# A change to a kernel

A Trainium2 kernel in raw Bass. Each change is traced through the code before it is run; then its result is given, and at the end why.

## The inputs

From the reference program:

~~~python
kernel_name = 'mk_adaln_ffn_d2_seqx_r4_f29fa9'
~~~

The reference program's inputs, by name, type and shape:

~~~text
x: float32 [8, 256, 1024]
condB_thresholds: float32 [8]
condB_deltas: float32 [8]
condB_zeropoints: float32 [8]
itok_B_0_2: int32 [8]
L0_ffn_router_w: float32 [4, 1024]
L0_ffn_A: float32 [4, 16, 1024]
L0_ffn_B: float32 [4, 1024, 16]
L1_cond_W: float32 [1024, 1024]
L1_cond_lora_A: float32 [5, 1024, 32]
L1_cond_lora_B_w: float32 [1024, 32]
L1_ffn_gate: float32 [8, 16]
L1_ffn_kernel: float32 [1024, 1024]
L1_ffn_bias: float32 [1024]
L1_ffn_lora_A: float32 [16, 32, 1024]
L1_ffn_lora_B: float32 [16, 1024, 32]
L1_ffn_lora_A_shared: float32 [32, 1024]
L1_ffn_lora_B_shared: float32 [1024, 32]
~~~

## The kernel

This version passes the check below. Parts that the changes do not touch are left out, as marked.

~~~python
import numpy as np
import concourse.bass as bass
from concourse import mybir
F32 = mybir.dt.float32
F32R = mybir.dt.float32r
I16 = mybir.dt.int16
I32 = mybir.dt.int32
U8 = mybir.dt.uint8
ALU = mybir.AluOpType
ACT = mybir.ActivationFunctionType
AX = mybir.AxisListType.X
P = 128
BATCH = 8
TOK = 256
TT = TOK // P
D = 1024
KT = D // P
G = 8
E, R0 = 4, 16
ER = E * R0
RT = ER + E
R = 32
NL = 16
RG = P // NL
NG = R // RG
LAB = 5
HALF = D // 2
HALVES = 2
STEPS = HALVES * KT
BG = P // R
# ... lines 31 to 33 left out
KPARTS = 4
WARM, WARMUPS = 256, 7
LORA0 = 4.0
LORA1 = 0.5
def build(nc, a, out_t, itok):
    arena = [(nc.sbuf_base + 31) // 32 * 32]
    def place(name, shape, dt, at=None, after=0):
        size = int(np.prod(shape[1:])) * mybir.dt.size(dt)
        size = (size + 31) // 32 * 32
        if at is None:
            at = arena[0]
            arena[0] += size
        t = nc.alloc_sbuf_tensor_at(name, shape, dt, offset=at + after)
        return t[:], at
    p_hi, _ = place("p_hi", [P, HALVES, KT, HALF], F32R)
# ... lines 49 to 55 stand in the diff
    xq, _ = place("xq", [P, 2, KT, TOK], F32)
    xs, xs_at = place("xs", [P, KT, TOK], F32)
    ost, ost_at = place("ost", [P, TT, D], F32)
    x_hi, x_hi_at = place("x_hi", [P, 2, KT, TOK], F32R)
    x_lo, x_lo_at = place("x_lo", [P, 2, KT, TOK], F32R)
    ub, ub_at = place("ub", [P, 2, KT, 2 * R], F32)
# ... lines 62 to 68 stand in the diff
    zt, zt_at = place("zt", [P, ZSLOTS, TOK], F32)
    ident, _ = place("ident", [P, P], F32R)
    ones, _ = place("ones", [P, P], F32R)
    small, _ = place("small", [P, 3 * G + BATCH + RG], F32)
    par = small[:, 0:3 * G].rearrange("p (a g) -> p a g", a=3)
    gate_rep, gsel = small[:, 3 * G:3 * G + BATCH], small[:, 3 * G + BATCH:]
    thr, _ = place("thr", [P, G], F32)
    inv, _ = place("inv", [P, G], F32)
    shift, _ = place("shift", [P, G], F32)
    unshift, _ = place("unshift", [P, G], F32)
    width, _ = place("width", [P, G], F32)
    before, _ = place("before", [P, TT, E, E], F32)
    lg, _ = place("lg", [P, TT, E], F32)
    beats, _ = place("beats", [P, TT, E, E], F32)
    ties, _ = place("ties", [P, TT, E, E], F32)
    rank, _ = place("rank", [P, TT, E], F32)
    best, _ = place("best", [P, TT], F32)
    gap, _ = place("gap", [P, TT, E], F32)
    expo, _ = place("expo", [P, TT, E], F32)
    gates, _ = place("gates", [P, TT, E], F32)
    total, _ = place("total", [P, TT], F32)
    itok_sb, _ = place("itok_sb", [1, BATCH], I32)
    gmix, _ = place("gmix", [P, RG, BATCH], F32)
    la, _ = place("la", [P, NG, D], F32, p_hi_at)
    lb, _ = place("lb", [P, NG, D], F32, p_lo_at)
    kst, _ = place("kst", [P, KT, HALF], F32, p_hi_at, half_bytes)
    aefft, _ = place("aefft", [P, KT, BATCH * R], F32, p_lo_at, half_bytes)
    alt, _ = place("alt", [P, BATCH // BG, D], F32, p_lo_at, half_bytes + KT * BATCH * R * 4)
    kp_hi, _ = place("kp_hi", [P, KT, HALF], F32R, x_hi_at)
    kp_lo, _ = place("kp_lo", [P, KT, HALF], F32R, x_lo_at)
    bias_raw, _ = place("bias_raw", [P, D], F32, ab_at)
    bias, _ = place("bias", [P, D], F32R, ab_at, D * 4)
# ... lines 101 to 103 left out
    wst = [place(f"wst{i}", [P, KT, P], F32, at)[0] for i, at in enumerate((ub_at, bet_at))]
    ident_raw, _ = place("ident_raw", [P, P], F32, zt_at)
    tst, _ = place("tst", [P, 2, D], F32, tb_at)
    warm, _ = place("warm", [P, WARM], F32, tb_at)
    bw, _ = place("bw", [P, KT, P], F32, xs_at, 2 * w_bytes)
    bwp, _ = place("bwp", [P, KT * 2 * R + R], F32R)
    bwp_k = bwp[:, 0:KT * 2 * R].rearrange("p (k c) -> p k c", k=KT)
    bu, _ = place("bu", [P, 2, 2 * R], F32)
    cbd, _ = place("cbd", [P, BATCH // BG, P], F32, zt_at, TOK * 4)
    bdmask, _ = place("bdmask", [P, P], F32, zt_at, P * 4)
    betp, _ = place("betp", [P, KT, 2 * ER], F32R, ost_at)
    assert arena[0] <= nc.sbuf_usable_end, (arena[0], nc.sbuf_usable_end)
    t_dram = nc.dram_tensor("t_dram", (R, BATCH, D), F32).ap()
    u_dram = nc.dram_tensor("u_dram", (BATCH, P, KT, R), F32).ap()
    bank = [nc.alloc_psum_tensor(f"bank{i}", [P, HALF], F32)[:] for i in range(8)]
# ... lines 119 to 126 stand in the diff
        sem(n) for n in ("bdmask_in", "ident_in", "before_in", "ab_in", "bw_in", "itok_in", "alt_in", "ra_in"))
    lb_in = [sem(f"lb_in{g}") for g in range(NG)]
    xq_in = [sem("xq_in0"), sem("xq_in1")]
    k2_in, w_in, bet_in = sem("k2_in"), [sem("w_in0"), sem("w_in1")], sem("bet_in")
    bias_in, x_done = sem("bias_in"), sem("x_done")
    ones_made, bias_hi_made, bias_made, taken = sem("ones_made"), sem("bias_hi_made"), sem("bias_made"), sem("taken")
    lora_in = [sem(f"lora_in{g}") for g in range(NG)]
    small_in, warm_made = sem("small_in"), sem("warm_made")
    k_part_in = [sem(f"k_part_in{i}") for i in range(KPARTS)]
    ab_hi_made, ab_lo_made = sem("ab_hi_made"), sem("ab_lo_made")
    xs_in, z_read = sem("xs_in"), sem("z_read")
    u_stored = [sem("u_stored0"), sem("u_stored1")]
    ub_in = [sem("ub_in0"), sem("ub_in1")]
    tb_in = [sem("tb_in0"), sem("tb_in1")]
    t_stored = [sem(f"t_stored{g}") for g in range(NG)]
    x_first_in = sem("x_first_in")
    out_stored = [sem("out_stored0"), sem("out_stored1")]
    ident_made = sem("ident_made")
    tables, table_step, gmix_made = sem("tables"), sem("table_step"), sem("gmix_made")
    afull, afree, tfull = sem("afull"), sem("afree"), sem("tfull")
    cfull, cbd_made = sem("cfull"), sem("cbd_made")
    kp_read = sem("kp_read")
    vfull, v_lo_made, v_made, v_copied = sem("vfull"), sem("v_lo_made"), sem("v_made"), sem("v_copied")
    bwp_padded, bwp_hi_made, bwp_made = sem("bwp_padded"), sem("bwp_hi_made"), sem("bwp_made")
    t_made = sem("t_made")
    kfull, k_sum, kp_hi_made, kp_lo_made = sem("kfull"), sem("k_sum"), sem("kp_hi_made"), sem("kp_lo_made")
    w_hi_made, w_lo_made = sem("w_hi_made"), sem("w_lo_made")
    ufull, u_made = sem("ufull"), sem("u_made")
    ofull, p_hi_made, ofree = sem("ofull"), sem("p_hi_made"), sem("ofree")
    abs_made, levels_made, raised = sem("abs_made"), sem("levels_made"), sem("raised")
    valued, begun, masked, merged = sem("valued"), sem("begun"), sem("masked"), sem("merged")
    mid_made, gate_step, gap_made, exp_made = sem("mid_made"), sem("gate_step"), sem("gap_made"), sem("exp_made")
    gates_made = sem("gates_made")
    mg_made, mgt_full, mgt_made = sem("mg_made"), sem("mgt_full"), sem("mgt_made")
# ... lines 161 to 167 left out
    XK = KT // XPARTS
    RING = len(obank)
    CRING = len(cols)
    TILES = TT * HALVES
# ... lines 172 to 179 left out
    TAKEN += [0] * (SLOTS - len(TAKEN))
    starts = [AHEAD + sum(TAKEN[:i]) for i in range(SLOTS + 1)]
    GROUPS = [ORDER[starts[i]:starts[i + 1]] for i in range(SLOTS)] + [[]]
    DONE = [max([-1] + [i for i in range(SLOTS) if (c, G - 1) in GROUPS[i]]) for c in range(BATCH)]
    MID, RANK, EXP, GATE, TURN, OUT = {}, {}, {}, {}, {}, {}
    for c, d in enumerate(DONE):
        mid_at, rank_at, exp_at, gate_at, turn_at, out_at = LAGS[c]
        MID[d + mid_at], RANK[d + rank_at], EXP[d + exp_at], GATE[d + gate_at], TURN[d + turn_at] = c, c, c, c, c
        OUT[d + out_at if c < ZSLOTS else max(d + out_at, STEPS + (c - ZSLOTS + 1) * KT)] = c
    OUT = {c: at for at, c in OUT.items()}
    OUT_AT = OUT
# ... lines 191 to 196 stand in the diff
        return m if m < KT else m + 2
    def load_of(n):
        return n if n < KT else 2 * KT - 1 - n if n < KT + 2 else n - 2
    def tile_of(n):
        return n if n < KT else STEPS - 1 - n
    def side(n):
        return n % 2 if n < KT else (n + 1) % 2
    def former(m):
        return {KT: KT - 1, KT + 1: KT - 2}.get(m, m - 2)
    ZEND = [max(b * KT - 1, OUT_AT[b] - STEPS, 1) for b in range(BATCH)]
    CLOSE = [max(b * KT + 1, ZEND[b] + 1) for b in range(BATCH)]
# ... lines 208 to 214 left out
        HOMES.append([third, fourth, second, first])
    def acc(c):
        return HOMES[c][0]
    def turn(c, g):
        return HOMES[c][0 if g == 0 else 1 + (g - 1) % 3]
    def group(g):
        return slice(G - 1 - g, G - g)
    x_v, w_v, k_v = a["xt"], a["w"], a["k"]
    KO = KT // KPARTS
    with nc.allow_non_contiguous_dma(reason="rows of 1 KB and small constants"), nc.Block() as block:
        @block.gpsimd
# ... lines 226 to 232 stand in the diff
                pool.dma_start(xq[:, c % 2], x_v[c]).then_inc(xq_in[c % 2], 16)
            for c in range(1, BATCH):
                quant_input(c)
        @block.sync
        def _(sp):
            sp.dma_start(small, a["small"]).then_inc(small_in, 16)
# ... lines 239 to 270 stand in the diff
                sp.dma_start(ub[:, s, :, R:2 * R], a["al"][bass.ds(label[b], 1)].rearrange("o p k r -> p (o k) r")).then_inc(ub_in[s], 16)
            def rows(b):
                sp.dma_start(tb[0:R, b % 2], t_dram[:, b]).then_inc(tb_in[b % 2], 16)
            def u_store(i):
                sp.wait_ge(u_made, i + 1)
                sp.dma_start(u_dram[:, :, i].rearrange("b p r -> p b r"), ust[:, i % 2].rearrange("p (b r) -> p b r", b=BATCH)).then_inc(u_stored[i % 2], 16)
            for m in range(2, LOADS):
                n = step_of(m)
                sp.wait_ge(w_hi_made, former(m) + 1)
# ... lines 280 to 285 stand in the diff
                    table_rows(m - TLAG)
                if m == KT + 2:
                    for g in range(NG):
                        sp.wait_ge(t_stored[g], 16)
                    sp.wait_ge(kfull, HALVES * KT)
                    for s in range(2):
                        rows(s)
                    sp.dma_start(bias_raw, a["bias"]).then_inc(bias_in, 16)
            for s in range(2):
                sp.wait_ge(u_stored[s], 16 * KT // 2)
            sp.wait_ge(w_hi_made, LOADS - 1)
# ... lines 297 to 311 left out
            for b in range(BATCH):
                if b + 2 < BATCH:
                    xs_load(b + 2)
                for t in range(TT):
                    if b + 1 < BATCH:
                        sp.wait_ge(taken, b * TILES + (t + 1) * HALVES)
                        sp.dma_start(out_t[b, t], ost[:, t]).then_inc(out_stored[t], 16)
                    else:
                        for h in range(HALVES):
                            at = slice(h * HALF, (h + 1) * HALF)
                            sp.wait_ge(taken, b * TILES + t * HALVES + h + 1)
                            sp.dma_start(out_t[b, t, :, at], ost[:, t, at]).then_inc(out_stored[t], 16)
# ... lines 324 to 326 left out
            for t in range(TT):
                sp.wait_ge(out_stored[t], 16 * (BATCH - 1 + HALVES))
        @block.scalar
        def _(act):
            def magnitude(c):
                if c:
                    act.wait_ge(masked, c * (G - 1))
                nc.scalar.activation(absx, xq[:, c % 2], ACT.Abs).then_inc(abs_made, 1)
            def levels(c, g):
                if g == 0 and c == 0:
                    act.wait_ge(x_first_in, 16)
                elif g == 0:
                    act.wait_ge(xq_in[c % 2], 16 * ((c + 1) // 2))
                if c * G + g >= 2:
                    act.wait_ge(raised, c * G + g - 1)
# ... lines 342 to 347 stand in the diff
                    act.wait_ge(merged, c * (G - 1) + g - 3)
                elif c and g < 3:
                    act.wait_ge(merged, c * (G - 1) + g - 2)
                nc.scalar.activation(val[:, turn(c, g)], level[:, g % 2], ACT.Relu, bias=shift[:, group(g)],
                                     scale=par[:, 1, group(g)]).then_inc(raised, 1)
            def quant(c, g):
                if g + 1 < G:
                    levels(c, g + 1)
                elif c + 1 < BATCH:
                    levels(c + 1, 0)
                raise_levels(c, g)
                if c and g == 0:
                    magnitude(c)
            def weight_hi(m):
                n = step_of(m)
                act.wait_ge(w_in[side(n)], 16 * (m // 2 + 1))
                if n >= 2:
                    act.wait_ge(ofull, n - 1)
                nc.scalar.activation(w_hi[side(n)], wst[side(n)], ACT.Copy).then_inc(w_hi_made, 1)
            def kp_split(h):
                for o in range(KT):
                    if h == 0 and o == 4:
                        weight_hi(0)
                    act.wait_ge(k_sum, h * KT + o + 1)
                    if h == 1 and o < KT - 1:
                        act.wait_ge(kp_read, o + 1)
                    elif h == 1:
# ... lines 375 to 377 left out
                    nc.scalar.activation(kp_hi[:, o], kst[:, o], ACT.Copy).then_inc(kp_hi_made, 1)
            def v_lo_rows(h):
# ... lines 380 to 382 left out
                nc.scalar.activation(tb[R:2 * R, 0, h * HALF:(h + 1) * HALF], vbank[h][0:R], ACT.Copy, scale=LORA1).then_inc(v_lo_made, 1)
            def v_copy():
                act.wait_ge(v_made, HALVES)
                nc.scalar.activation(tb[R:2 * R, 1], tb[R:2 * R, 0], ACT.Copy).then_inc(v_copied, 1)
            def bwp_hi():
                act.wait_ge(bw_in, 16)
                nc.scalar.activation(bwp_k[:, :, R:2 * R], bw[:, :, 0:R], ACT.Copy).then_inc(bwp_hi_made, 1)
# ... lines 390 to 392 left out
            def gated_out(c):
# ... lines 394 to 396 left out
                nc.scalar.activation(zt[2 * R:P, c % ZSLOTS], mgbank[ER:2 * ER, 0:TOK], ACT.Copy).then_inc(mgt_made, 1)
            def x_part(c, p):
# ... lines 399 to 403 left out
                part = slice(p * XK, (p + 1) * XK)
                nc.scalar.activation(x_hi[:, c % 2, part], xs[:, part], ACT.Copy).then_inc(x_hi_made, 1)
            def bu_out(c):
# ... lines 407 to 409 left out
                nc.scalar.activation(bu[2 * R:P, c % 2], zbank[ER:2 * ER, TOK:TOK + 2 * R], ACT.Copy).then_inc(bu_made, 1)
            def bp_lo_out():
                for h in range(HALVES):
                    act.wait_ge(bpfull, h + 1)
                    for g in range(2, NG):
                        act.wait_ge(t_stored[g], 16)
                    nc.scalar.activation(tb[2 * R:P, 0, h * HALF:(h + 1) * HALF], sbank[h][0:ER], ACT.Copy).then_inc(bp_lo_made, 1)
            def bp_copy():
                act.wait_ge(bp_made, HALVES)
                nc.scalar.activation(tb[2 * R:P, 1], tb[2 * R:P, 0], ACT.Copy).then_inc(bp_copied, 1)
            def bias_hi():
                act.wait_ge(bias_in, 16)
                nc.scalar.activation(bias, bias_raw, ACT.Copy).then_inc(bias_hi_made, 1)
            def out_tile(n):
                c, (t, h) = n // TILES, divmod(n % TILES, HALVES)
                act.wait_ge(ofull, STEPS + n + 1)
                if c:
                    act.wait_ge(out_stored[t], 16 * c)
                nc.scalar.activation(ost[:, t, h * HALF:(h + 1) * HALF], cols[n % CRING], ACT.Copy).then_inc(taken, 1)
            def rows_out(n):
# ... lines 430 to 436 stand in the diff
                for i in range(2):
                    last = nc.scalar.activation(
                        aefft[:, 2 * m + i].rearrange("p (b g r) -> p b g r", b=BATCH, g=NG),
# ... lines 440 to 446 stand in the diff
            nc.scalar.activation(ident, ident_raw, ACT.Copy).then_inc(ident_made, 1)
            def u_out(n):
# ... lines 449 to 460 stand in the diff
            levels(0, 1)
            raise_levels(0, 1)
            levels(0, 2)
            def p_out(n):
                act.wait_ge(ofull, n + 1)
                h, i = n // KT, tile_of(n)
                nc.scalar.activation(p_hi[:, h, i], obank[n % RING], ACT.Copy).then_inc(p_hi_made, 1)
# ... lines 468 to 477 stand in the diff
                if n == KT - 1:
                    kp_split(1)
                if n - 1 in V_AT:
                    v_lo_rows(V_AT.index(n - 1))
                if n - 3 == V_AT[1]:
                    v_copy()
                if n == STEPS - 1:
                    act.wait_ge(ofull, STEPS - 1)
                    act.wait_ge(bet_in, 16)
                    nc.scalar.activation(betp, bet, ACT.Copy).then_inc(bet_hi_made, 1)
                if n in OUT:
# ... lines 489 to 505 left out
            for q in range(BATCH * KT + LAG + 1):
                b, j = divmod(q, KT)
                if q - 1 in ZEND:
# ... lines 509 to 512 left out
                    nc.scalar.activation(zt[0:2 * R, z % ZSLOTS], zbank[0:2 * R, 0:TOK], ACT.Copy).then_inc(zt_made, 1)
# ... lines 514 to 533 left out
        def _(dve):
            def value(c, g):
                dve.wait_ge(raised, c * G + g + 1)
                v = val[:, turn(c, g)]
                nc.vector.tensor_scalar(v, v, width[:, group(g)], unshift[:, group(g)], ALU.min, ALU.add).then_inc(valued, 1)
            def mask(c, g):
# ... lines 540 to 542 left out
                elif g >= 3:
                    dve.wait_ge(merged, c * (G - 1) + g - 2)
                nc.vector.tensor_scalar(inside[:, g % 2], absx, thr[:, group(g)], None, ALU.is_gt).then_inc(masked, 1)
            def merge(c, g):
# ... lines 547 to 552 left out
                nc.vector.copy_predicated(val[:, acc(c)], inside[:, g % 2], val[:, turn(c, g)]).then_inc(merged, 1)
            def begin(c):
                dve.wait_ge(valued, c * G + 1)
                dve.wait_ge(abs_made, c + 1)
                nc.vector.scalar_tensor_tensor(val[:, acc(c)], absx, thr[:, group(0)], val[:, acc(c)],
# ... lines 558 to 566 left out
            def weight_lo(m):
# ... lines 568 to 571 left out
                nc.vector.tensor_tensor(w_lo[side(n)], wst[side(n)], w_hi[side(n)].bitcast(F32), ALU.subtract).then_inc(w_lo_made, 1)
            def v_add(h):
                dve.wait_ge(v_lo_made, h + 1)
                row = tb[R:2 * R, 0, h * HALF:(h + 1) * HALF]
                nc.vector.scalar_tensor_tensor(row, vbank[h][R:2 * R], LORA1, row, ALU.mult, ALU.add).then_inc(v_made, 1)
            def bp_add(h):
                dve.wait_ge(bp_lo_made, h + 1)
                at = slice(h * HALF, (h + 1) * HALF)
                nc.vector.tensor_tensor(tb[2 * R:P, 0, at], sbank[h][ER:2 * ER], tb[2 * R:P, 0, at], ALU.add).then_inc(bp_made, 1)
            def k_add(h, o):
                if h:
                    dve.wait_ge(k2_in, 16)
                else:
                    dve.wait_ge(k_part_in[o // KO], 16)
                dve.wait_ge(kfull, h * KT + o + 1)
                nc.vector.tensor_tensor(kst[:, o], kring[h][o % len(kring[h])], kst[:, o], ALU.add).then_inc(k_sum, 1)
            def kp_lo_part(h):
                if h:
                    dve.wait_ge(vfull, 1)
                for o in range(KT):
                    if h == 0 and o == 1:
                        weight_lo(0)
                    dve.wait_ge(kp_hi_made, h * KT + o + 1)
                    nc.vector.tensor_tensor(kp_lo[:, o], kst[:, o], kp_hi[:, o].bitcast(F32), ALU.subtract).then_inc(kp_lo_made, 1)
            nc.vector.memset(warm, 1.0).then_inc(warm_made, 1)
            nc.vector.memset(ones.bitcast(F32), 1.0).then_inc(ones_made, 1)
            nc.vector.memset(bwp[:, KT * 2 * R:].bitcast(F32), 0.0).then_inc(bwp_padded, 1)
            dve.wait_ge(small_in, 16)
            nc.vector.max(thr, par[:, 0])
            nc.vector.reciprocal(inv, par[:, 1])
# ... lines 602 to 612 left out
            def order(c):
                n = c * GATE_STEPS
                mid = midbank[:, 0:TT * RT].rearrange("p (t m) -> p t m", t=TT)
                dve.wait_ge(mid_made, c + 1)
                dve.wait_ge(before_in, 16)
                logits = mid[:, :, ER:RT]
# ... lines 619 to 626 left out
                nc.vector.tensor_tensor(gap, lg, best.unsqueeze(2).to_broadcast([P, TT, E]), ALU.subtract).then_inc(gap_made, 1)
# ... lines 628 to 630 left out
                nc.vector.tensor_tensor(beats, beats, ties, ALU.add).then_inc(gate_step, 1)
                dve.wait_ge(gate_step, n + 6)
                nc.vector.reduce_sum(rank, beats, AX).then_inc(gate_step, 1)
            def gate(c):
                n = c * GATE_STEPS
                mid = midbank[:, 0:TT * RT].rearrange("p (t m) -> p t m", t=TT)
                dve.wait_ge(exp_made, c + 1)
                dve.wait_ge(gate_step, n + 7)
                then(nc.vector.scalar_tensor_tensor(gates, rank, TOP_K, expo, ALU.is_lt, ALU.mult), n + 8)
                then(nc.vector.reduce_sum(total, gates, AX), n + 9)
                then(nc.vector.reciprocal(total, total), n + 10)
                nc.vector.scalar_tensor_tensor(gates, gates, LORA0, total.unsqueeze(2).to_broadcast([P, TT, E]),
                                               ALU.mult, ALU.mult).then_inc(gates_made, 1)
                dve.wait_ge(gates_made, c + 1)
                nc.vector.tensor_tensor(mg[:, :, ER:2 * ER].rearrange("p t (e r) -> p t e r", e=E), mid[:, :, 0:ER].rearrange("p t (e r) -> p t e r", e=E),
                                        gates.unsqueeze(3).to_broadcast([P, TT, E, R0]), ALU.mult).then_inc(mg_made, 1)
            def x_part(c, p):
                dve.wait_ge(x_hi_made, c * XPARTS + p + 1)
# ... lines 649 to 666 stand in the diff
            weight_lo(1)
            begin(0)
            mask(0, 1)
            quant(0, 1)
            def ranks(k):
                if k in RANK:
                    order(RANK[k])
                if k in GATE:
                    gate(GATE[k])
            def p_out(n):
                dve.wait_ge(p_hi_made, n + 1)
                h, i = n // KT, tile_of(n)
                if n < KT:
# ... lines 680 to 688 stand in the diff
                if n:
                    p_out(n - 1)
                if n - 1 in V_AT:
                    v_add(V_AT.index(n - 1))
                if n == STEPS - 1:
# ... lines 694 to 700 stand in the diff
            p_out(STEPS - 1)
            for p in range(XPARTS):
                x_part(0, p)
            dve.wait_ge(bias_hi_made, 1)
            nc.vector.tensor_tensor(bias[R:2 * R], bias_raw[R:2 * R], bias[R:2 * R].bitcast(F32),
                                    ALU.subtract).then_inc(bias_made, 1)
            for b in range(BATCH):
                for j in range(KT):
                    ranks(slot(b, j))
                    for c, g in GROUPS[slot(b, j)]:
                        quant(c, g)
                    if b == 0 and j == 0:
                        for h in range(HALVES):
                            bp_add(h)
                    if b + 1 < BATCH and j - 1 in XAT:
                        x_part(b + 1, XAT.index(j - 1))
        @block.tensor
        def _(pe):
            mm = nc.tensor.matmul
            gm = gmix.rearrange("p r b -> p (r b)")
            def keep_warm(n):
                for _ in range(n):
                    mm(obank[3][:, 0:WARM], warm[:, 0:P], warm, start=True, stop=True)
            pe.wait_ge(warm_made, 1)
            keep_warm(WARMUPS)
# ... lines 726 to 731 stand in the diff
                   start=True, stop=True).then_inc(kfull, 1)
            def v_product(h):
                pe.wait_ge(bwp_padded, 1)
                pe.wait_ge(t_made, NG * HALVES)
                pe.wait_ge(bwp_made, 1)
                pe.wait_ge(kp_lo_made, (h + 1) * KT)
                for o in range(KT):
                    mm(vbank[h][0:3 * R], bwp[:, 2 * R * o:2 * R * o + 3 * R], kp_hi[:, o], start=o == 0, stop=False)
                    last = mm(vbank[h][0:3 * R], bwp[:, 2 * R * o:2 * R * o + 3 * R], kp_lo[:, o], start=False, stop=o == KT - 1)
                last.then_inc(vfull, 1)
            for g in range(NG):
                pe.wait_ge(lora_in[g], 16)
                for o in range(KT):
                    at = o % 2 * BATCH * R + g * BATCH * RG
                    last = mm(obank[o // 2][:, at:at + BATCH * RG], la[:, g, o * P:(o + 1) * P], gm, start=True, stop=True)
                    if g == NG - 1 and o % 2:
                        last.then_inc(afull, 1)
            pe.wait_ge(bw_in, 16)
# ... lines 750 to 765 stand in the diff
                if c:
                    pe.wait_ge(mgt_made, c)
                else:
                    pe.wait_ge(v_made, 1)
                for t in range(TT):
                    for k in range(KT):
                        last = mm(midbank[:, t * RT:(t + 1) * RT], val[:, acc(c), k, t * P:(t + 1) * P], ra[:, k],
                                  start=k == 0, stop=k == KT - 1)
                last.then_inc(mid_made, 1)
            def gated_turn(c):
                pe.wait_ge(mg_made, c + 1)
                if c == 0:
                    pe.wait_ge(mg_zeroed, 1)
                for t in range(TT):
                    last = mm(mgbank[:, t * P:(t + 1) * P], mg[:, t], ident.bitcast(F32), start=True, stop=True)
                last.then_inc(mgt_full, 1)
            def z_begin(c):
# ... lines 783 to 788 left out
                else:
                    pe.wait_ge(v_made, HALVES)
                for k in range(KT):
                    last = mm(zbank[ER:2 * ER, TOK:TOK + 2 * R], bet[:, k, ER:2 * ER], ub[:, t, k], start=k == 0, stop=k == KT - 1)
                last.then_inc(bufull, 1)
                pe.wait_ge(xs_in, 16 * (c + 1))
                for k in range(KT):
                    last = mm(zbank[0:2 * R, 0:TOK], ub[:, t, k], xs[:, k], start=k == 0, stop=False)
                last.then_inc(z_read, 1)
            def z_end(c):
                pe.wait_ge(bu_made, c + 1)
                pe.wait_ge(mgt_made, c + 1)
# ... lines 801 to 825 stand in the diff
                for o in range(KT):
                    if n % KT == 0:
# ... lines 828 to 845 stand in the diff
                    mid(MID[n])
                if n in TURN:
                    gated_turn(TURN[n])
            pe.wait_ge(bet_lo_made, 1)
            pe.wait_ge(k_sum, HALVES * KT)
            for h in range(HALVES):
                for o in range(KT):
                    k = tile_of(h * KT + o)
                    pe.wait_ge(ofree, h * KT + o + 1)
                    mm(sbank[h], betp[:, k], p_hi[:, h, k], start=o == 0, stop=False)
                    last = mm(sbank[h], betp[:, k], p_lo[:, h, k], start=False, stop=o == KT - 1)
                last.then_inc(bpfull, 1)
            z_begin(0)
            def close(n):
                c, (t, h) = n // TILES, divmod(n % TILES, HALVES)
                mm(cols[n % CRING], zt[:, c % ZSLOTS, t * P:(t + 1) * P], tb[:, c % 2, h * HALF:(h + 1) * HALF],
                   start=False, stop=True).then_inc(ofull, 1)
            for q in range(BATCH * KT):
                b, j = divmod(q, KT)
                n, part = divmod(q, 2)
                s, (t, h) = b % 2, divmod(n % TILES, HALVES)
                if j == 0:
                    pe.wait_ge(x_lo_made, (b + 1) * XPARTS)
                if part == 0:
                    if n < RING:
                        pe.wait_ge(ofree, STEPS)
                    elif n < CRING:
                        pe.wait_ge(bp_made, HALVES)
                    else:
                        pe.wait_ge(taken, n - CRING + 1)
                o, at = cols[n % CRING], slice(t * P, (t + 1) * P)
                if part == 0:
# ... lines 878 to 880 left out
                    mm(o, ones, bias[:, h * HALF:(h + 1) * HALF], start=True, stop=False)
                for k in range(part * KT // 2, (part + 1) * KT // 2):
                    mm(o, x_hi[:, s, k, at], p_hi[:, h, k], start=False, stop=False)
                    mm(o, x_hi[:, s, k, at], p_lo[:, h, k], start=False, stop=False)
                    last = mm(o, x_lo[:, s, k, at], p_hi[:, h, k], start=False, stop=False)
                if j == KT - 1:
                    last.then_inc(x_done, 1)
                if q in ZEND:
                    z_end(ZEND.index(q))
                if q in CLOSE:
# ... lines 891 to 893 left out
                    pe.wait_ge(v_made, HALVES)
                    pe.wait_ge(v_copied, 1)
                    pe.wait_ge(bp_made, HALVES)
# ... lines 897 to 900 left out
                elif part and q > CLOSE[b]:
                    close(n)
                if slot(b, j) in MID:
                    mid(MID[slot(b, j)])
# ... lines 905 to 908 left out
def kernel(**inputs):
# ... lines 910 to 914 left out
    before = np.broadcast_to((i4[None, :] < i4[:, None]).astype(np.float32), (P, TT, E, E))
    arrays = {
        "xt": c(v["x"].reshape(BATCH, TOK, KT, P).transpose(0, 3, 2, 1)),
# ... lines 918 to 920 left out
        "ra": c(np.concatenate([v["L0_ffn_A"].reshape(ER, D), v["L0_ffn_router_w"]]).reshape(RT, KT, P).transpose(2, 1, 0)),
        "bet": c(np.tile(v["L0_ffn_B"].reshape(E, KT, P, R0).transpose(2, 1, 0, 3).reshape(P, KT, ER), (1, 1, 2))),
        "w": c(v["L1_cond_W"].reshape(KT, P, KT, P).transpose(2, 1, 0, 3)),
        "k": c(v["L1_ffn_kernel"].reshape(KT, P, HALVES, HALF).transpose(2, 1, 0, 3)),
        "ab": c(np.tile(np.stack([v["L1_ffn_lora_A_shared"], v["L1_ffn_lora_B_shared"].T], 1), (3, 1, 1))),
        "la": c(v["L1_ffn_lora_A"].transpose(1, 0, 2).reshape(NG, P, D).transpose(1, 0, 2)),
        "lb": c(v["L1_ffn_lora_B"].transpose(2, 0, 1).reshape(NG, P, D).transpose(1, 0, 2)),
        "bw": c(np.tile(v["L1_cond_lora_B_w"].reshape(KT, P, R).transpose(1, 0, 2), (1, 1, BG))),
        "al": c(v["L1_cond_lora_A"].reshape(LAB, KT, P, R).transpose(0, 2, 1, 3)),
        "alt": c(v["L1_cond_lora_A"].transpose(0, 2, 1)),
        "bias": c(np.where((i16 % P == 0)[:, None] | (i16 == R)[:, None], v["L1_ffn_bias"][None, :], np.float32(0))),
        "bdmask": (i16[:, None] // R == i16[None, :] // R).astype(np.float32),
        "ident": np.eye(P, dtype=np.float32),
# ... lines 934 to 938 left out
    out_t = nc.dram_tensor("out_t", (BATCH, TT, P, D), F32, kind="ExternalOutput").ap()
# ... lines 940 to 942 left out
    return r.results[0]["out_t"].reshape(BATCH, TOK, D)
~~~

## The check

Each version is built for the chip and then run in the instruction-level simulator with its race detector on. The run must end, and the outputs must be finite and agree with the reference within bounds. A version can fail by a data race, a semaphore race, a deadlock, NaN or inf, wrong values, a read of memory that it has not written, or a refusal by the build. The simulator fills memory that was never written with NaN and refuses most reads of bytes that still belong to an earlier tile.

## Change 1, to the kernel above

~~~diff
--- before.py
+++ after.py
@@ -49,7 +49,7 @@
     p_lo, p_lo_at = place("p_lo", [P, HALVES, KT, HALF], F32R)
     p_hi_at = p_lo_at - HALVES * KT * HALF * 4
     half_bytes = KT * HALF * 4
-    val, _ = place("val", [P, 4, KT, TOK], F32)
+    val, val_at = place("val", [P, 4, KT, TOK], F32)
     absx, _ = place("absx", [P, KT, TOK], F32)
     level, _ = place("level", [P, 2, KT, TOK], I16)
     inside, _ = place("inside", [P, 2, KT, TOK], U8)
@@ -62,7 +62,7 @@
     tb, tb_at = place("tb", [P, 2, D], F32)
     ust, _ = place("ust", [P, 2, BATCH * R], F32)
     ab, ab_at = place("ab", [3 * R, 2, D], F32R)
-    ab_raw, _ = place("ab_raw", [3 * R, 2, D], F32, x_lo_at)
+    ab_raw, _ = place("ab_raw", [3 * R, 2, D], F32, val_at, 3 * KT * TOK * 4)
     ra, _ = place("ra", [P, KT, RT], F32)
     bet, bet_at = place("bet", [P, KT, 2 * ER], F32)
     mg, _ = place("mg", [P, TT, 2 * ER], F32)
@@ -119,8 +119,9 @@
     obank, sbank, cols = bank[0:4], bank[4:6], bank[0:6]
     zbank, midbank = bank[6], bank[7]
     vbank, cbank = [midbank, zbank], midbank
-    kring = [[sbank[0], sbank[1], zbank], [zbank, sbank[1]]]
-    ubank = sbank[0][:, 0:BATCH * R]
+    kring = [[obank[1], obank[2], obank[3], sbank[1], zbank, obank[0]], [sbank[1]]]
+    tbank = [midbank, zbank]
+    ubank = [sbank[0][:, i * BATCH * R:(i + 1) * BATCH * R] for i in range(2)]
     mgbank = midbank[:, HALF // 2:HALF]
     sem = nc.alloc_semaphore
     bdmask_in, ident_in, before_in, ab_in, bw_in, itok_in, alt_in, ra_in = (
@@ -191,6 +192,7 @@
     OUT = {at: c for c, at in OUT_AT.items()}
     XAT, ZAT = (1, 3), 4
     V_AT = (4, 10)
+    AB_PARTS = [(0, slice(0, D)), (1, slice(0, HALF)), (1, slice(HALF, D))]
     LOADS = STEPS - 2
     TLAG = 3
     def step_of(m):
@@ -226,7 +228,7 @@
         def _(pool):
             def quant_input(c):
                 if c == 1:
-                    pool.wait_ge(alt_in, 16 * BATCH)
+                    pool.wait_ge(w_in[0], 16 * 2)
                 if c >= 2:
                     pool.wait_ge(levels_made, (c - 1) * G)
                     pool.wait_ge(abs_made, c - 1)
@@ -239,32 +241,29 @@
             sp.dma_start(itok_sb, itok).then_inc(itok_in, 16)
             for g in range(NG):
                 sp.dma_start(la[:, g], a["la"][:, g]).then_inc(lora_in[g], 16)
+            sp.dma_start(ab_raw, a["ab"]).then_inc(ab_in, 16)
             sp.dma_start(bw, a["bw"]).then_inc(bw_in, 16)
-            sp.dma_start(ab_raw, a["ab"]).then_inc(ab_in, 16)
+            for i in range(KPARTS):
+                if i == KPARTS // 2:
+                    sp.dma_start(wst[0], w_v[0]).then_inc(w_in[0], 16)
+                sp.dma_start(kst[:, i * KO:(i + 1) * KO], k_v[0, :, i * KO:(i + 1) * KO]).then_inc(k_part_in[i], 16)
+            sp.dma_start(ident_raw, a["ident"]).then_inc(ident_in, 16)
             sp.dma_start(bdmask, a["bdmask"]).then_inc(bdmask_in, 16)
-            sp.dma_start(ident_raw, a["ident"]).then_inc(ident_in, 16)
-            for i in range(KPARTS):
-                sp.dma_start(kst[:, i * KO:(i + 1) * KO], k_v[0, :, i * KO:(i + 1) * KO]).then_inc(k_part_in[i], 16)
-            sp.dma_start(wst[0], w_v[0]).then_inc(w_in[0], 16)
             sp.wait_ge(itok_in, 16)
             label = [sp.value_load(itok_sb[0:1, b:b + 1], min_val=0, max_val=LAB - 1) for b in range(BATCH)]
             for b in range(BATCH):
                 sp.dma_start(alt[b % BG * R:(b % BG + 1) * R, b // BG],
                              a["alt"][bass.ds(label[b], 1)].rearrange("o r i -> (o r) i")).then_inc(alt_in, 16)
+            sp.dma_start(wst[1], w_v[1]).then_inc(w_in[1], 16)
             sp.dma_start(xq[:, 0], x_v[0]).then_inc(x_first_in, 16)
             for g in range(NG):
                 sp.dma_start(lb[:, g], a["lb"][:, g]).then_inc(lb_in[g], 16)
-                if g == 0:
-                    sp.dma_start(wst[1], w_v[1]).then_inc(w_in[1], 16)
             sp.dma_start(before, a["before"]).then_inc(before_in, 16)
             sp.dma_start(ra, a["ra"]).then_inc(ra_in, 16)
             def table_rows(g):
                 sp.wait_ge(t_made, HALVES * (g + 1))
                 at = g // 2 * 2 * R
                 sp.dma_start(t_dram[g * RG:(g + 1) * RG].rearrange("r b d -> (r b) d"), tst[at:at + 2 * R, g % 2]).then_inc(t_stored[g], 16)
-            sp.wait_ge(kp_hi_made, KT)
-            sp.wait_ge(kp_lo_made, KT)
-            sp.dma_start(kst, k_v[1]).then_inc(k2_in, 16)
             def adapters(b):
                 s = b % 2
                 sp.dma_start(ub[:, s, :, 0:R], u_dram[b]).then_inc(ub_in[s], 16)
@@ -280,6 +279,10 @@
                 sp.wait_ge(w_lo_made, former(m) + 1)
                 sp.wait_ge(ufull, min(former(m) + 1, KT))
                 sp.dma_start(wst[side(n)], w_v[tile_of(n)]).then_inc(w_in[side(n)], 16)
+                if m == 2:
+                    sp.wait_ge(kp_hi_made, KT)
+                    sp.wait_ge(kp_lo_made, KT)
+                    sp.dma_start(kst, k_v[1]).then_inc(k2_in, 16)
                 if m - 2 < KT:
                     u_store(m - 2)
                 if 0 <= m - TLAG < NG:
@@ -342,6 +345,8 @@
                 nc.scalar.activation(level[:, g % 2], xq[:, c % 2], ACT.Copy, scale=inv[:, group(g)]).then_inc(levels_made, 1)
             def raise_levels(c, g):
                 act.wait_ge(levels_made, c * G + g + 1)
+                if g == 3 and c == 0:
+                    act.wait_ge(ab_lo_made, len(AB_PARTS))
                 if g == 3 and c:
                     act.wait_ge(mid_made, c)
                 elif g >= 4:
@@ -430,7 +435,7 @@
                 g, h = divmod(n, HALVES)
                 act.wait_ge(tfull, n + 1)
                 at = g // 2 * 2 * R
-                nc.scalar.activation(tst[at:at + 2 * R, g % 2, h * HALF:(h + 1) * HALF], midbank[h * 2 * R:(h + 1) * 2 * R],
+                nc.scalar.activation(tst[at:at + 2 * R, g % 2, h * HALF:(h + 1) * HALF], tbank[g % 2][h * 2 * R:(h + 1) * 2 * R],
                                      ACT.Copy).then_inc(t_made, 1)
             for m in range(KT // 2):
                 act.wait_ge(afull, m + 1)
@@ -440,7 +445,8 @@
                         obank[m][:, i * BATCH * R:(i + 1) * BATCH * R].rearrange("p (g r b) -> p b g r", g=NG, b=BATCH), ACT.Copy)
                 last.then_inc(afree, 1)
             act.wait_ge(ab_in, 16)
-            nc.scalar.activation(ab, ab_raw, ACT.Copy).then_inc(ab_hi_made, 1)
+            for part in AB_PARTS:
+                nc.scalar.activation(ab[(slice(None),) + part], ab_raw[(slice(None),) + part], ACT.Copy).then_inc(ab_hi_made, 1)
             kp_split(0)
             bwp_hi()
             act.wait_ge(ident_in, 16)
@@ -449,12 +455,10 @@
                 act.wait_ge(ufull, n + 1)
                 if n >= 2:
                     act.wait_ge(u_stored[n % 2], 16 * (n // 2))
-                nc.scalar.activation(ust[:, n % 2], ubank, ACT.Copy).then_inc(u_made, 1)
+                nc.scalar.activation(ust[:, n % 2], ubank[n % 2], ACT.Copy).then_inc(u_made, 1)
             act.wait_ge(tables, 1)
-            u_out(0)
             levels(0, 0)
             raise_levels(0, 0)
-            act.wait_ge(cfull, 1)
             act.wait_ge(bwp_made, 1)
             weight_hi(1)
             magnitude(0)
@@ -468,10 +472,10 @@
             for n in range(STEPS):
                 if n and n + 1 < STEPS and n + 1 not in (KT, KT + 1):
                     weight_hi(load_of(n + 1))
-                if 0 < n < KT:
-                    u_out(n)
                 if n:
                     p_out(n - 1)
+                if 0 < n <= KT:
+                    u_out(n - 1)
                 if 0 < n <= NG:
                     for i in range(HALVES):
                         rows_out((n - 1) * HALVES + i)
@@ -649,18 +653,21 @@
                 part = slice(p * XK, (p + 1) * XK)
                 nc.vector.tensor_tensor(x_lo[:, c % 2, part], xs[:, part], x_hi[:, c % 2, part].bitcast(F32),
                                         ALU.subtract).then_inc(x_lo_made, 1)
-            dve.wait_ge(ab_hi_made, 1)
-            lo_a, lo_b = slice(R, 2 * R), slice(2 * R, 3 * R)
-            nc.vector.tensor_tensor(ab[lo_a, 0], ab_raw[lo_a, 0], ab[lo_a, 0].bitcast(F32), ALU.subtract).then_inc(ab_lo_made, 1)
-            nc.vector.tensor_tensor(ab[lo_b, 1], ab_raw[lo_b, 1], ab[lo_b, 1].bitcast(F32), ALU.subtract).then_inc(ab_lo_made, 1)
+            def ab_lo(n):
+                dve.wait_ge(ab_hi_made, n + 1)
+                at = (slice(2 * R, 3 * R) if n else slice(R, 2 * R),) + AB_PARTS[n]
+                nc.vector.tensor_tensor(ab[at], ab_raw[at], ab[at].bitcast(F32), ALU.subtract).then_inc(ab_lo_made, 1)
+            ab_lo(0)
+            ab_lo(1)
+            for o in range(KT):
+                k_add(0, o)
+            kp_lo_part(0)
             dve.wait_ge(cfull, 1)
             dve.wait_ge(bdmask_in, 16)
             for q in range(BATCH // BG):
                 last = nc.vector.scalar_tensor_tensor(cbd[:, q], cbank[:, q * P:(q + 1) * P], LORA1, bdmask, ALU.mult, ALU.mult)
             last.then_inc(cbd_made, 1)
-            for o in range(KT):
-                k_add(0, o)
-            kp_lo_part(0)
+            ab_lo(2)
             dve.wait_ge(bwp_hi_made, 1)
             nc.vector.tensor_tensor(bwp_k[:, :, 0:R], bw[:, :, 0:R], bwp_k[:, :, R:2 * R].bitcast(F32), ALU.subtract).then_inc(bwp_made, 1)
             value(0, 0)
@@ -680,9 +687,10 @@
                     dve.wait_ge(tfull, n // HALVES * HALVES + HALVES)
                 nc.vector.tensor_tensor(p_lo[:, h, i], obank[n % RING], p_hi[:, h, i].bitcast(F32), ALU.subtract).then_inc(ofree, 1)
             for n in range(STEPS):
-                if 0 < n < KT:
-                    k_add(1, n - 1)
+                if 1 < n < KT:
+                    k_add(1, n - 2)
                 if n == KT:
+                    k_add(1, KT - 1)
                     kp_lo_part(1)
                 if n and n + 1 < STEPS and n + 1 not in (KT, KT + 1):
                     weight_lo(load_of(n + 1))
@@ -694,7 +702,7 @@
                     dve.wait_ge(bet_hi_made, 1)
                     nc.vector.tensor_tensor(betp[:, :, 0:ER], bet[:, :, 0:ER], betp[:, :, ER:2 * ER].bitcast(F32), ALU.subtract).then_inc(bet_lo_made, 1)
                 if n == KT - 1:
-                    k_add(1, n)
+                    k_add(1, n - 1)
                 for c, g in GROUPS[n]:
                     quant(c, g)
                 ranks(n)
@@ -726,6 +734,8 @@
             pe.wait_ge(gmix_made, 1)
             def k_update(h, o):
                 ring = len(kring[h])
+                if h and o == 0:
+                    pe.wait_ge(ab_lo_made, 3)
                 if h or o >= ring:
                     pe.wait_ge(k_sum, h * KT + max(o - ring + 1, 0))
                 mm(kring[h][o % ring], ab[:, 0, o * P:(o + 1) * P], ab[:, 1, h * HALF:(h + 1) * HALF],
@@ -750,16 +760,37 @@
             for o in range(KT):
                 pe.wait_ge(afree, o // 2 + 1)
                 last = mm(cbank[:, 0:BATCH * R], bw[:, o], aefft[:, o], start=o == 0, stop=o == KT - 1)
+                if o == KT // 2:
+                    pe.wait_ge(afree, KT // 2)
+                    pe.wait_ge(ab_lo_made, 2)
+                if o >= KT // 2:
+                    k_update(0, o - KT // 2)
             last.then_inc(cfull, 1)
-            pe.wait_ge(ab_lo_made, 2)
-            for o in range(KT):
+            for o in range(KT // 2, KT):
                 k_update(0, o)
+            def u_product(n):
+                pe.wait_ge(w_in[n % 2], 16 * (n // 2 + 1))
+                if n >= 2:
+                    pe.wait_ge(u_made, n - 1)
+                for o in range(KT):
+                    mm(ubank[n % 2], wst[n % 2][:, o], aefft[:, o], start=o == 0, stop=False)
+            def u_adapters(n):
+                pe.wait_ge(alt_in, 16 * BATCH)
+                pe.wait_ge(cbd_made, 1)
+                for q in range(BATCH // BG):
+                    last = mm(ubank[n % 2][:, q * P:(q + 1) * P], alt[:, q, n * P:(n + 1) * P], cbd[:, q],
+                              start=False, stop=q == BATCH // BG - 1)
+                last.then_inc(ufull, 1)
             def table_product(n):
                 g, h = divmod(n, HALVES)
                 pe.wait_ge(lb_in[g], 16)
-                if g:
-                    pe.wait_ge(t_made, HALVES * g)
-                mm(midbank[h * 2 * R:(h + 1) * 2 * R], gm, lb[:, g, h * HALF:(h + 1) * HALF], start=True, stop=True).then_inc(tfull, 1)
+                if g == 0:
+                    pe.wait_ge(cbd_made, 1)
+                elif g == 1:
+                    pe.wait_ge(k_sum, KT)
+                else:
+                    pe.wait_ge(t_made, HALVES * (g - 1))
+                mm(tbank[g % 2][h * 2 * R:(h + 1) * 2 * R], gm, lb[:, g, h * HALF:(h + 1) * HALF], start=True, stop=True).then_inc(tfull, 1)
             def mid(c):
                 pe.wait_ge(merged, (c + 1) * (G - 1))
                 pe.wait_ge(ra_in, 16)
@@ -801,25 +832,14 @@
                 mm(zbank[0:2 * R, 0:TOK], bu[2 * R:P, c % 2], zt[2 * R:P, c % ZSLOTS], start=False, stop=True).then_inc(zfull, 1)
             for n in range(STEPS):
                 h, i = n // KT, tile_of(n)
-                if h == 0:
-                    pe.wait_ge(w_in[n % 2], 16 * (n // 2 + 1))
-                    if i:
-                        pe.wait_ge(u_made, i)
-                    else:
-                        pe.wait_ge(k_sum, KT)
-                    for o in range(KT):
-                        mm(ubank, wst[n % 2][:, o], aefft[:, o], start=o == 0, stop=False)
-                    if n == 0:
-                        pe.wait_ge(alt_in, 16 * BATCH)
-                        pe.wait_ge(cbd_made, 1)
-                    for q in range(BATCH // BG):
-                        last = mm(ubank[:, q * P:(q + 1) * P], alt[:, q, i * P:(i + 1) * P], cbd[:, q],
-                                  start=False, stop=q == BATCH // BG - 1)
-                    last.then_inc(ufull, 1)
-                    if n == KT - 1:
-                        k_update(1, n)
-                    if n in MID:
-                        mid(MID[n])
+                if n < KT - 1:
+                    u_product(n)
+                    if n:
+                        u_adapters(n)
+                if n == KT - 1:
+                    k_update(1, n - 1)
+                if h == 0 and n in MID:
+                    mid(MID[n])
                 pe.wait_ge(w_lo_made, load_of(n) + 1)
                 if n >= RING:
                     pe.wait_ge(ofree, n - RING + 1)
@@ -828,18 +848,25 @@
                         pe.wait_ge(kp_lo_made, h * KT + o + 1)
                     mm(obank[n % RING], w_hi[side(n)][:, o], kp_hi[:, o], start=o == 0, stop=False)
                     mm(obank[n % RING], w_hi[side(n)][:, o], kp_lo[:, o], start=False, stop=False)
-                    if o == 0 and i * P // HALF == h:
+                    if o == KT - 2 and i * P // HALF == h:
                         pe.wait_ge(ident_made, 1)
                         mm(obank[n % RING][:, i * P % HALF:i * P % HALF + P], ident, ident, start=False, stop=False)
                     last = mm(obank[n % RING], w_lo[side(n)][:, o], kp_hi[:, o], start=False, stop=o == KT - 1)
                     if n == KT - 1 and o < KT - 1:
                         last.then_inc(kp_read, 1)
+                    if n == KT - 1 and o == KT // 2:
+                        k_update(1, n)
                 last.then_inc(ofull, 1)
+                if n == 0:
+                    u_adapters(0)
                 if n < NG:
                     for i in range(HALVES):
                         table_product(n * HALVES + i)
-                if n < KT - 1:
-                    k_update(1, n)
+                if n == KT - 1:
+                    u_product(n)
+                    u_adapters(n)
+                if 0 < n < KT - 1:
+                    k_update(1, n - 1)
                 if n in V_AT:
                     v_product(V_AT.index(n))
                 if n in MID and h:
~~~

### Trace

1. The diff, hunk by hunk.
- `val_at` is named. `ab_raw` moves from `x_lo_at` to `val_at + 3*KT*TOK*4`.
- `kring` is rebuilt, `tbank = [midbank, zbank]` is new, and `ubank` becomes two halves of `sbank[0]`. `AB_PARTS` is new.
- Pool's wait for c=1 is now `w_in[0] >= 32`. The SP loads are reordered, and the second `kst` load moves to m==2.
- ACT: raise g==3 of c=0 waits on `ab_lo_made`, `rows_out` uses `tbank`, `ab` is split in parts, and `u_out(n-1)` runs at steps 1 to 8. The `cfull` wait is gone.
- DVE: `k_add(0,*)` and `kp_lo_part(0)` come before the `cfull` wait, and `k_add(1,*)` runs one step later.
- PE: `k_update(0,0..3)` sits inside the cbank loop, `u_product`/`u_adapters` are split, tables get two banks, `k_update(1,*)` moves, and the ident matmul moves to o==KT-2.

2. Space and `ab_raw`. Its size is 2*1024*4 = 8192 bytes and one `val` slot is 8*256*4 = 8192, so it fills slot 3 exactly. If `HOMES[0]` starts in slot order (that line is left out), slot 3 is first written by `raise_levels(0,3)`. ACT there waits `ab_lo_made >= 3`, so all three DVE reads are over, and ACT's own reads with them, since each `ab_lo(n)` waits `ab_hi_made` n+1. `kp_lo` no longer overlays `ab_raw`, so `ab_lo(2)` after `kp_lo_part(0)` reads intact bytes.

3. `ab` parts. `k_update(0,o)` reads `ab[:,0]` and `ab[:,1,0:HALF]` after `ab_lo_made >= 2`, which covers the lo rows R:2R of a and 2R:3R of b's first half. Half 1 waits for 3 at `k_update(1,0)`. Each lo part waits `ab_hi_made n+1`. Covered.

4. First-half ring. o=0..5 use obank1, obank2, obank3, sbank1, zbank, obank0; o=6 and 7 return to obank1 and obank2 with `k_sum` 1 and 2. ACT read the obanks for `aefft`; PE waits `afree >= 4` at o==4, before `k_update(0,0)`. At n=0 PE writes obank0 after `kp_lo_made >= 1`, and DVE issues kp_lo after all eight k_adds. Their reads are done.

5. Did the moves expose `bw` to `w_hi`/`w_lo`, whose placement is left out? `weight_hi(0)` follows `k_sum >= 4`, hence `kfull >= 4`, hence `k_update(0,3)`, issued after the last cbank matmul. The Trainium skill's TensorE page says matmuls complete in program order, so PE's reads of `bw` are over. `weight_lo(0)` follows `kfull 8`. ACT's removed `cfull` wait is implied by `bwp_made`, since DVE waited `cfull` earlier.

6. SP at m==2: `w_hi_made 1`, `w_lo_made 1` and `ufull 1` guard `wst[0]`; `kp_hi_made 8` and `kp_lo_made 8` guard `kst`. Pool's `w_in[0] >= 32` needs this second load, itself issued after the first was consumed, so no other increment meets it. ACT step 1 needs that load for `weight_hi(2)` and SP does not need ACT step 1 first; `u_store(0)` comes after it. No cycle.

7. Tables. g=0 on midbank waits `cbd_made`; g=1 on zbank waits `k_sum 8`; g=2 waits `t_made 2`, g=3 `t_made 4`. The last two each free the bank used two groups before. `v_product(0)` waits `t_made 8`. The h halves lie on partitions 0-63 and 64-127, different quadrants.

8. `ubank`. R=32 and BATCH=8, so each half has 256 fp32: columns 0:256 and 256:512, together one 2 KiB bank. PE at n=1 runs `u_product(1)`:
`pe.wait_ge(w_in[n % 2], 16 * (n // 2 + 1))`
`if n >= 2: pe.wait_ge(u_made, n - 1)`
So at n=1 there is no wait on `u_made`. ACT in step 1 runs `u_out(0)`: `act.wait_ge(ufull, 1)`, then reads `ubank[0]` on all 128 partitions. Is there an order between that read and PE's write of `ubank[1]`? After `ufull 1` PE does `table_product(0,1)`, then goes to `u_product(1)`. Those waits are `lb_in`, `cbd_made` and `w_in[1] >= 16`; none comes from `u_out(0)`.

9. A middle trip, n=4: `u_product(4)` waits `u_made >= 3`, which is `u_out(2)`. `u_out(3)` reads columns 256:512 after `ufull 4`, while PE writes columns 0:256. Other waits before it, such as `t_made 4` at g=3, come from ACT step 2 and say nothing of `u_out(3)`. At n=7 the wait is `u_made 6`, leaving `u_out(6)` open. The bytes are disjoint, but bank and quadrants are the same. The Trainium skill's PSUM page says a TensorE write and a ScalarE read there collide even at disjoint columns. The old code waited `u_made` i before each reuse. This stays open.

10. Does the start flag of the other half harm values? Each half's group is closed before the other starts: `u_adapters(0)` precedes `u_product(1)`. Clearing bits leaves data, so values hold.

11. Second-half k ring, sbank1 alone: `k_update(1,o)` waits `k_sum 8+o`. `k_update(1,6)` wants 14, given by `k_add(1,5)` at DVE step 7. `k_update(1,7)` wants 15, given by `k_add(1,6)` in the same step. PE and DVE agree.

12. ACT at step 7 runs `kp_split(1)`, whose o=7 waits `k_sum 16`. That is now `k_add(1, KT-1)` at DVE n==8, after DVE's `GROUPS[7]` and `ranks(7)`; formerly it came before them. DVE's `value` waits `raised`. ACT's quant loop is not in the printed lines before `kp_split(1)`, so it would follow. If `GROUPS[7]` waits for raises that ACT issues only after `kp_split(1)`, this is a cycle. `TAKEN` and ACT's quant loop are left out, so this cannot be settled and the hang stays conditional.

13. Tail. `u_product(7)` reads `wst[1]`, and reload m=8 waits `ufull 8`. `aefft` and `alt` are overwritten by `p_lo` half 1 only after `ofull 9`. `sbank[0]` for bp follows `bet_lo_made`, which follows ACT's `u_out(7)`. The moved ident matmul still lies between start and stop.

14. Weighing. The printed lines give one definite unordered pair: PE's `u_product(n)` against ACT's `u_out(n-1)` in `sbank[0]`, met first at n=1. The step 7 cycle depends on an unseen table and comes later. The forecast is a PSUM bank conflict. The doubt is whether the detector compares banks or only bytes.

Verdict before the run: it fails with a data race (chance of passing: 27 in 100).

### Result

The version failed with a data race.

~~~text
PsumBankConflict: PSUM bank conflict (core 0): Activation READ(bank4) and the earlier PE WRITE(bank4) both use PSUM bank 4, partitions 0-31, and nothing orders them: the earlier instruction is PE instruction #102 and engine Activation is only synchronized with PE instructions through #90.
Prior Instruction I-2276 :  PE Matmult out=[dt.float32@bank4_set+384:[[512, 128], [1, 128]]] in=[dt.float32@cbd_110_set+128:[[256, 128], [1, 128]], dt.float32@alt_93_set+1152:[[2048, 128], [1, 128]]] start_tensor_calc=False stop_tensor_calc=True tile_size=(128, 128) tile_position=(0, 0)  update:S[ufull]++1
Current Instruction I-513 : ACT Activation wait:S[ufull]>=1 out=[dt.float32@ust_62_set:[[512, 128], [1, 256]]] in=[dt.float32@bank4_set:[[512, 128], [1, 256]], 0, 1, 0] func=ActivationFunctionType.Copy  update:S[u_made]++1
~~~

## Trying a fix

Steps 8 and 9 found this. PE's write at `bank4+384` is `u_adapters(1)`, since `alt+1152` is 1024+128; ACT's read is `u_out(0)`, which waits only `ufull>=1`. Every `u_product(n)` after the first must wait `u_made` n, because both halves share bank 4.

~~~diff
--- before.py
+++ after.py
@@ -771,6 +771,6 @@
             def u_product(n):
                 pe.wait_ge(w_in[n % 2], 16 * (n // 2 + 1))
-                if n >= 2:
-                    pe.wait_ge(u_made, n - 1)
+                if n:
+                    pe.wait_ge(u_made, n)
                 for o in range(KT):
                     mm(ubank[n % 2], wst[n % 2][:, o], aefft[:, o], start=o == 0, stop=False)
~~~

Every write to bank 4 after the first group now follows the last ACT read of it. `u_out(n-1)` needs `ofull` n and `ufull` n, both posted before PE reaches `u_product(n)`, also at n=7, so the printed lines show no cycle. PE now also depends on ACT's quantising of step n-1, whose schedule is left out. The conditional hang of step 12 remains the larger risk, with `k_add(1, KT-1)` behind `GROUPS[7]`. Chance of passing: 66 in 100.

The patched version passed the check.

The run confirms that waiting `u_made` n before each reuse removes the bank conflict, and that the build meets no deadlock or race behind it; the patched version was not run on a chip. The patch cures the fault. It gives up the overlap that the two halves of `ubank` were meant to allow: `u_product(n)` now waits for `u_out(n-1)`, as with a single buffer. The rest of the change stays, and its other hunks were not tested alone.

## Why change 1 failed

The deciding rule is in the Trainium skill's PSUM page: a TensorE write and a ScalarE read of one bank and quadrant collide even at disjoint columns, with status 1004 and mostly wrong read data.

Before the change, one `ubank` served every step, and `pe.wait_ge(u_made, i)` came before each reuse. The relaxed wait would suit two banks, not two halves of one. A chip would be harmed whenever the two overlap (not run).

The trace in hindsight. Step 8 decided it: "So at n=1 there is no wait on `u_made`", with step 9 adding the bank rule. Step 8 set the read against `u_product(1)`; the message names the `u_adapters(1)` matmul right behind it, under the same missing wait.

Step 14's doubt whether the detector compares banks or bytes is settled: banks. Step 1's "`k_add(1,*)` runs one step later" is wrong for `k_add(1, 6)`, which stays in step 7 and only moves later within it, as step 11 has it. Step 12's conditional hang rested on the left-out `TAKEN` and ACT lines. The patched version keeps `k_add(1, KT - 1)` at n == KT and passed, so that cycle does not arise there; the run does not show which left-out line prevents it. Step 2 assumed the left-out order of `HOMES[0]`, and step 5 reasoned about an unseen `w_hi`/`w_lo` placement. The passing run reports no fault at either.

To carry over. When a PSUM buffer is split into two alternating halves and its reuse wait is relaxed by one trip, check that the halves lie in different banks or in different 32-partition quadrants. Disjoint columns of one bank and quadrant still need the PE write ordered against the other engine's read.
